# Rebalancing the indexer-query copies between ScalarE and VectorE, and sharing the last round of query placement between two DMA issuers

A Trainium2 kernel in raw Bass, reviewed for correctness before it was run.

## The reference

~~~python
import numpy as np
import jax
import jax.numpy as jnp
def _softmax(x, axis=-1):
    return jax.nn.softmax(x, axis=axis)
def _gelu(x):
    return jax.nn.gelu(x, approximate=True)
def _silu(x):
    return jax.nn.silu(x)
def _sigmoid(x):
    return jax.nn.sigmoid(x)
def _layernorm(x, axis=-1, eps=1e-05):
    m = jnp.mean(x, axis=axis, keepdims=True)
    v = jnp.var(x, axis=axis, keepdims=True)
    return (x - m) / jnp.sqrt(v + eps)
def _scatter_add(tgt, idx, src, axis=0):
    return tgt.at[idx].add(src)
def _segment_sum(src, seg, n):
    return jax.ops.segment_sum(src, seg, n)
kernel_name = 'mk_macaron_d1_jaxref_r8_1a96ea'
def setup_inputs(seed: int=0):
    np.random.seed(seed)
    _w = jnp.asarray
    def _L0_attn_setup():
        import jax, jax.numpy as jnp
        import numpy as np
        B, L = (2, 128)
        D_MODEL, D_CKV, D_CQ = (128, 32, 64)
        N_HEAD, D_HEAD, D_ROPE = (8, 64, 32)
        N_IDX_HEAD = 4
        K_TS, LW = (96, 64)
        ROPE_BASE = 10000.0
        def _pope(x, angles):
            cos, sin = (jnp.cos(angles), jnp.sin(angles))
            mu1, mu2 = jnp.split(jax.nn.softplus(x), 2, axis=-1)
            return jnp.concatenate([mu1 * cos - mu2 * sin, mu1 * sin + mu2 * cos], axis=-1)
        def _forward(x, W_dkv, W_uk, W_uv, W_dq, W_uq, W_qr, W_kr, W_out, idx_wq, idx_wk, idx_w, raw_delta):
            B_, L_, _ = x.shape
            c_kv = x @ W_dkv
            q_i = (x @ idx_wq).reshape(B_, L_, N_IDX_HEAD, D_HEAD)
            k_i = x @ idx_wk
            s_i = jax.nn.relu(jnp.einsum('bthd,bsd->bths', q_i, k_i))
            I = jnp.einsum('bths,h->bts', s_i, idx_w)
            qpos = jnp.arange(L_)[:, None]
            kpos = jnp.arange(L_)[None, :]
            local = (kpos >= qpos - LW + 1) & (kpos <= qpos)
            causal = kpos > qpos
            I = jnp.where(local[None], jnp.inf, I)
            I = jnp.where(causal[None], -jnp.inf, I)
            kk = min(K_TS, L_)
            _, idx = jax.lax.top_k(I, kk)
            bi = jnp.arange(B_)[:, None, None]
            key_c = (c_kv @ W_uk)[bi, idx].reshape(B_, L_, kk, N_HEAD, D_HEAD)
            value = (c_kv @ W_uv)[bi, idx].reshape(B_, L_, kk, N_HEAD, D_HEAD)
            c_q = x @ W_dq
            query_c = (c_q @ W_uq).reshape(B_, L_, N_HEAD, D_HEAD)
            half = D_ROPE // 2
            theta = 1.0 / ROPE_BASE ** (2.0 * jnp.arange(half, dtype=jnp.float32) / D_ROPE)
            delta = -2.0 * jnp.pi * jax.nn.sigmoid(raw_delta)
            angles_q = jnp.arange(L_, dtype=jnp.float32)[:, None] * theta[None, :] + delta
            query_r = _pope((c_q @ W_qr).reshape(B_, L_, N_HEAD, D_ROPE), angles_q[None, :, None, :])
            kr_sel = (x @ W_kr)[bi, idx]
            angles_k = jnp.arange(kk, dtype=jnp.float32)[:, None] * theta[None, :] + delta
            key_r = _pope(kr_sel, angles_k[None, None, :, :])
            scale = (D_HEAD + D_ROPE) ** (-0.5)
            q_c = query_c.transpose(0, 2, 1, 3)
            q_r = query_r.transpose(0, 2, 1, 3)
            k_c = key_c.transpose(0, 3, 1, 2, 4)
            v = value.transpose(0, 3, 1, 2, 4)
            scores = (jnp.einsum('bhld,bhlkd->bhlk', q_c, k_c) + jnp.einsum('bhld,blkd->bhlk', q_r, key_r)) * scale
            attn = jax.nn.softmax(scores.astype(jnp.float32), axis=-1).astype(v.dtype)
            out = jnp.einsum('bhlk,bhlkd->bhld', attn, v)
            out = out.transpose(0, 2, 1, 3).reshape(B_, L_, N_HEAD * D_HEAD)
            return out @ W_out
        key = jax.random.key(seed)
        ks = jax.random.split(key, 14)
        def w(k, shape, fan_in):
            return jax.random.normal(k, shape, dtype=jnp.float32) * fan_in ** (-0.5)
        return {'x': jax.random.normal(ks[0], (B, L, D_MODEL), dtype=jnp.float32), 'W_dkv': w(ks[1], (D_MODEL, D_CKV), D_MODEL), 'W_uk': w(ks[2], (D_CKV, N_HEAD * D_HEAD), D_CKV), 'W_uv': w(ks[3], (D_CKV, N_HEAD * D_HEAD), D_CKV), 'W_dq': w(ks[4], (D_MODEL, D_CQ), D_MODEL), 'W_uq': w(ks[5], (D_CQ, N_HEAD * D_HEAD), D_CQ), 'W_qr': w(ks[6], (D_CQ, N_HEAD * D_ROPE), D_CQ), 'W_kr': w(ks[7], (D_MODEL, D_ROPE), D_MODEL), 'W_out': w(ks[8], (N_HEAD * D_HEAD, D_MODEL), N_HEAD * D_HEAD), 'idx_wq': w(ks[9], (D_MODEL, N_IDX_HEAD * D_HEAD), D_MODEL), 'idx_wk': w(ks[10], (D_MODEL, D_HEAD), D_MODEL), 'idx_w': jnp.ones((N_IDX_HEAD,), dtype=jnp.float32), 'raw_delta': jax.random.normal(ks[11], (D_ROPE // 2,), dtype=jnp.float32) * 0.1}
    _L0_attn_in = _L0_attn_setup()
    def _L0_ffn_setup():
        import jax, jax.numpy as jnp
        import numpy as np
        B, S, D, H, E, K, F = (1, 128, 128, 16, 8, 2, 512)
        def layernorm(x, g, b, eps=1e-05):
            m = x.mean(-1, keepdims=True)
            v = ((x - m) ** 2).mean(-1, keepdims=True)
            return (x - m) * jax.lax.rsqrt(v + eps) * g + b
        key = jax.random.key(seed)
        ks = jax.random.split(key, 8)
        n = lambda k, shape, sc: jax.random.normal(k, shape, dtype=jnp.float32) * sc
        return {'x': n(ks[0], (B, S, D), 1.0), 'w_qkv': n(ks[1], (D, 3 * D), D ** (-0.5)), 'w_o': n(ks[2], (D, D), D ** (-0.5)), 'g1': jnp.ones((D,), jnp.float32), 'b1': jnp.zeros((D,), jnp.float32), 'wg': n(ks[3], (D, E), D ** (-0.5)), 'w1': n(ks[4], (E, D, F), D ** (-0.5)), 'bb1': jnp.zeros((E, F), jnp.float32), 'w2': n(ks[5], (E, F, D), F ** (-0.5)), 'bb2': jnp.zeros((E, D), jnp.float32), 'g2': jnp.ones((D,), jnp.float32), 'b2': jnp.zeros((D,), jnp.float32)}
    _L0_ffn_in = _L0_ffn_setup()
    _d = {'L0_attn_x': _L0_attn_in['x'], 'L0_attn_W_dkv': _L0_attn_in['W_dkv'], 'L0_attn_W_uk': _L0_attn_in['W_uk'], 'L0_attn_W_uv': _L0_attn_in['W_uv'], 'L0_attn_W_dq': _L0_attn_in['W_dq'], 'L0_attn_W_uq': _L0_attn_in['W_uq'], 'L0_attn_W_qr': _L0_attn_in['W_qr'], 'L0_attn_W_kr': _L0_attn_in['W_kr'], 'L0_attn_W_out': _L0_attn_in['W_out'], 'L0_attn_idx_wq': _L0_attn_in['idx_wq'], 'L0_attn_idx_wk': _L0_attn_in['idx_wk'], 'L0_attn_idx_w': _L0_attn_in['idx_w'], 'L0_attn_raw_delta': _L0_attn_in['raw_delta'], 'L0_ffn_w_qkv': _L0_ffn_in['w_qkv'], 'L0_ffn_w_o': _L0_ffn_in['w_o'], 'L0_ffn_g1': _L0_ffn_in['g1'], 'L0_ffn_b1': _L0_ffn_in['b1'], 'L0_ffn_wg': _L0_ffn_in['wg'], 'L0_ffn_w1': _L0_ffn_in['w1'], 'L0_ffn_bb1': _L0_ffn_in['bb1'], 'L0_ffn_w2': _L0_ffn_in['w2'], 'L0_ffn_bb2': _L0_ffn_in['bb2'], 'L0_ffn_g2': _L0_ffn_in['g2'], 'L0_ffn_b2': _L0_ffn_in['b2']}
    _x0 = _d['L0_attn_x']
    _d['L0_attn_x'] = jax.random.normal(jax.random.fold_in(jax.random.key(seed), 1), (2, 1024, 128), dtype=_x0.dtype)
    del _x0
    return _d
def reference(L0_attn_x, L0_attn_W_dkv, L0_attn_W_uk, L0_attn_W_uv, L0_attn_W_dq, L0_attn_W_uq, L0_attn_W_qr, L0_attn_W_kr, L0_attn_W_out, L0_attn_idx_wq, L0_attn_idx_wk, L0_attn_idx_w, L0_attn_raw_delta, L0_ffn_w_qkv, L0_ffn_w_o, L0_ffn_g1, L0_ffn_b1, L0_ffn_wg, L0_ffn_w1, L0_ffn_bb1, L0_ffn_w2, L0_ffn_bb2, L0_ffn_g2, L0_ffn_b2):
    def _L0_attn_ref(x, W_dkv, W_uk, W_uv, W_dq, W_uq, W_qr, W_kr, W_out, idx_wq, idx_wk, idx_w, raw_delta):
        import jax, jax.numpy as jnp
        import numpy as np
        B, L = (2, 128)
        D_MODEL, D_CKV, D_CQ = (128, 32, 64)
        N_HEAD, D_HEAD, D_ROPE = (8, 64, 32)
        N_IDX_HEAD = 4
        K_TS, LW = (96, 64)
        ROPE_BASE = 10000.0
        def _pope(x, angles):
            cos, sin = (jnp.cos(angles), jnp.sin(angles))
            mu1, mu2 = jnp.split(jax.nn.softplus(x), 2, axis=-1)
            return jnp.concatenate([mu1 * cos - mu2 * sin, mu1 * sin + mu2 * cos], axis=-1)
        def _forward(x, W_dkv, W_uk, W_uv, W_dq, W_uq, W_qr, W_kr, W_out, idx_wq, idx_wk, idx_w, raw_delta):
            B_, L_, _ = x.shape
            c_kv = x @ W_dkv
            q_i = (x @ idx_wq).reshape(B_, L_, N_IDX_HEAD, D_HEAD)
            k_i = x @ idx_wk
            s_i = jax.nn.relu(jnp.einsum('bthd,bsd->bths', q_i, k_i))
            I = jnp.einsum('bths,h->bts', s_i, idx_w)
            qpos = jnp.arange(L_)[:, None]
            kpos = jnp.arange(L_)[None, :]
            local = (kpos >= qpos - LW + 1) & (kpos <= qpos)
            causal = kpos > qpos
            I = jnp.where(local[None], jnp.inf, I)
            I = jnp.where(causal[None], -jnp.inf, I)
            kk = min(K_TS, L_)
            _, idx = jax.lax.top_k(I, kk)
            bi = jnp.arange(B_)[:, None, None]
            key_c = (c_kv @ W_uk)[bi, idx].reshape(B_, L_, kk, N_HEAD, D_HEAD)
            value = (c_kv @ W_uv)[bi, idx].reshape(B_, L_, kk, N_HEAD, D_HEAD)
            c_q = x @ W_dq
            query_c = (c_q @ W_uq).reshape(B_, L_, N_HEAD, D_HEAD)
            half = D_ROPE // 2
            theta = 1.0 / ROPE_BASE ** (2.0 * jnp.arange(half, dtype=jnp.float32) / D_ROPE)
            delta = -2.0 * jnp.pi * jax.nn.sigmoid(raw_delta)
            angles_q = jnp.arange(L_, dtype=jnp.float32)[:, None] * theta[None, :] + delta
            query_r = _pope((c_q @ W_qr).reshape(B_, L_, N_HEAD, D_ROPE), angles_q[None, :, None, :])
            kr_sel = (x @ W_kr)[bi, idx]
            angles_k = jnp.arange(kk, dtype=jnp.float32)[:, None] * theta[None, :] + delta
            key_r = _pope(kr_sel, angles_k[None, None, :, :])
            scale = (D_HEAD + D_ROPE) ** (-0.5)
            q_c = query_c.transpose(0, 2, 1, 3)
            q_r = query_r.transpose(0, 2, 1, 3)
            k_c = key_c.transpose(0, 3, 1, 2, 4)
            v = value.transpose(0, 3, 1, 2, 4)
            scores = (jnp.einsum('bhld,bhlkd->bhlk', q_c, k_c) + jnp.einsum('bhld,blkd->bhlk', q_r, key_r)) * scale
            attn = jax.nn.softmax(scores.astype(jnp.float32), axis=-1).astype(v.dtype)
            out = jnp.einsum('bhlk,bhlkd->bhld', attn, v)
            out = out.transpose(0, 2, 1, 3).reshape(B_, L_, N_HEAD * D_HEAD)
            return out @ W_out
        return _forward(x, W_dkv, W_uk, W_uv, W_dq, W_uq, W_qr, W_kr, W_out, idx_wq, idx_wk, idx_w, raw_delta)
    def _L0_ffn_ref(x, w_qkv, w_o, g1, b1, wg, w1, bb1, w2, bb2, g2, b2):
        import jax, jax.numpy as jnp
        import numpy as np
        B, S, D, H, E, K, F = (1, 128, 128, 16, 8, 2, 512)
        def layernorm(x, g, b, eps=1e-05):
            m = x.mean(-1, keepdims=True)
            v = ((x - m) ** 2).mean(-1, keepdims=True)
            return (x - m) * jax.lax.rsqrt(v + eps) * g + b
        b, s, d = x.shape
        hd = d // H
        qkv = x @ w_qkv
        q, k, v = jnp.split(qkv, 3, axis=-1)
        to_heads = lambda t: t.reshape(b, s, H, hd).transpose(0, 2, 1, 3)
        q, k, v = (to_heads(q), to_heads(k), to_heads(v))
        scores = jnp.einsum('bhqd,bhkd->bhqk', q, k) / jnp.sqrt(jnp.float32(hd))
        causal = jnp.tril(jnp.ones((s, s), bool))
        scores = jnp.where(causal, scores, jnp.finfo(scores.dtype).min)
        attn = jax.nn.softmax(scores, axis=-1)
        o = jnp.einsum('bhqk,bhkd->bhqd', attn, v)
        o = o.transpose(0, 2, 1, 3).reshape(b, s, d) @ w_o
        h = layernorm(x + o, g1, b1)
        probs = jax.nn.softmax(h @ wg, axis=-1)
        topv, topi = jax.lax.top_k(probs, K)
        topv = topv / topv.sum(-1, keepdims=True)
        w = (topv[..., None] * jax.nn.one_hot(topi, E, dtype=h.dtype)).sum(-2)
        h1 = jax.nn.gelu(jnp.einsum('bsd,edf->ebsf', h, w1) + bb1[:, None, None, :])
        y = jnp.einsum('ebsf,efd->ebsd', h1, w2) + bb2[:, None, None, :]
        moe = jnp.einsum('ebsd,bse->bsd', y, w)
        return layernorm(h + moe, g2, b2)
    x = L0_attn_x
    x = x + 0.5 * _L0_ffn_ref(_layernorm(x, axis=-1), L0_ffn_w_qkv, L0_ffn_w_o, L0_ffn_g1, L0_ffn_b1, L0_ffn_wg, L0_ffn_w1, L0_ffn_bb1, L0_ffn_w2, L0_ffn_bb2, L0_ffn_g2, L0_ffn_b2)
    x = x + _L0_attn_ref(_layernorm(x, axis=-1), L0_attn_W_dkv, L0_attn_W_uk, L0_attn_W_uv, L0_attn_W_dq, L0_attn_W_uq, L0_attn_W_qr, L0_attn_W_kr, L0_attn_W_out, L0_attn_idx_wq, L0_attn_idx_wk, L0_attn_idx_w, L0_attn_raw_delta)
    x = x + 0.5 * _L0_ffn_ref(_layernorm(x, axis=-1), L0_ffn_w_qkv, L0_ffn_w_o, L0_ffn_g1, L0_ffn_b1, L0_ffn_wg, L0_ffn_w1, L0_ffn_bb1, L0_ffn_w2, L0_ffn_bb2, L0_ffn_g2, L0_ffn_b2)
    return x
_drawn_inputs = setup_inputs
def setup_inputs(seed=0):
    import zlib
    import numpy as np
    out = dict(_drawn_inputs(seed))
    spreads = {'L0_attn_idx_w': (1.0, 0.2),
     'L0_ffn_g1': (1.0, 0.2),
     'L0_ffn_b1': (0.0, 0.1),
     'L0_ffn_bb1': (0.0, 0.1),
     'L0_ffn_bb2': (0.0, 0.1),
     'L0_ffn_g2': (1.0, 0.2),
     'L0_ffn_b2': (0.0, 0.1)}
    factors = {}
    for name, (base, spread) in spreads.items():
        noise = np.random.default_rng([zlib.crc32(name.encode()), seed]).standard_normal(out[name].shape)
        drawn = base * np.exp(spread * noise) if base else spread * noise
        out[name] = jnp.asarray(drawn.astype(out[name].dtype))
    for name, factor in factors.items():
        out[name] = (out[name] * factor).astype(out[name].dtype)
    return out
~~~

## The kernel before

This version passed the check below.

Parts that the change does not touch are left out, as marked.

~~~python
from contextlib import ExitStack
import numpy as np
import concourse.bass as bass
from concourse import mybir
F32 = mybir.dt.float32
BF16 = mybir.dt.bfloat16
F32R = mybir.dt.float32r
U32 = mybir.dt.uint32
F16 = mybir.dt.float16
ALU = mybir.AluOpType
ACT = mybir.ActivationFunctionType
AX_X = mybir.AxisListType.X
P = 128
B, L, D = 2, 1024, 128
TOK = B * L
NT = TOK // P
TB = L // P
BANK = 512
NG = TOK // BANK
H, HD = 16, 8
PAIRS = B * H // 2
E, F = 8, 512
FC = F // P
FFN_EPS = 1e-5
NEG = -1.0e30
PARTS = 2
STRIP = 32
VW = HD + 1
TILE = 64
PRODS = PARTS * PARTS * HD
MAXROWS = 3
ROWS = PRODS + MAXROWS
RING = 4
NH, DH, DC, DCQ, DR = 8, 64, 32, 64, 32
NIH = 4
LW, KTS = 64, 96
NSEL = KTS - LW
HALF = DR // 2
BT = 16
NB = B * L // BT
GB = BT // 4
PHASES = B * TB // 2
PER = NB // PHASES
GR = 6
OHR = 8
SHIFT = 4
AHEAD = 5
OHPARTS = 3
ROWKV = 2 * DR + DC
ROWG = ROWKV + DC
# ... lines 51 to 94 left out
ONEHOTS = onehots()
OH_AT = {i: [n for n, u in enumerate(ONEHOTS) if u[0] == i] for i in range(NB)}
INDEX = index_units()
IX_AT = {u[1:]: v for v, u in enumerate(INDEX)}
SCORED = [v for v, u in enumerate(INDEX) if u[2] is not None]
STEPS = select_steps()
QORDER = [1, 3, 4, 6, 0, 2, 5, 7]
QPLACE = [QORDER.index(t) for t in range(TB)]
MSLOTS = 5
# ... lines 104 to 107 left out
UNITS = len(PASS1)
GROUPS = [(0, 1), (2, 3), (4, 5), (6, 7), (8,)]
GROUP_OF = [g for u in range(UNITS) for g, us in enumerate(GROUPS) if u in us]
EARLY = 4
HALFWAY = 5
S_RING = 3
PT_RING = 6
TOTAL = UNITS * PAIRS
# ... lines 116 to 127 left out
CUT = [u for u in range(UNITS) if diagonals(u)]
VSIZE = (2 * TB - 1) * VW + STRIP
ROW_LOADS = 16 * (2 * 3 + 1)
FIRST_LOADS = 16 * 2 * 2 * PARTS
VISITS = PAIRS // RING
# ... lines 133 to 135 left out
ARENA = 36992 * 4
# ... lines 137 to 158 left out
def rotations():
    theta = (1.0 / np.float32(10000.0) ** (np.float32(2.0) * np.arange(HALF, dtype=np.float32) / np.float32(DR))).astype(np.float32)
    th = np.tile(theta.astype(np.float64), P // HALF)[:, None]
# ... lines 162 to 174 left out
def build(nc, ins, const_ap, rot_ap, mask_ap, out):
# ... lines 176 to 178 left out
    q_rows = nc.dram_tensor("q_rows", (PAIRS, 2, PARTS, HD, L), F32, kind="Internal").ap()
    k_rows = nc.dram_tensor("k_rows", (PAIRS, 2, HD, PARTS, L), F32, kind="Internal").ap()
    zero_rows = nc.dram_tensor("zero_rows", (MAXROWS, L), F32, kind="Internal").ap()
    wt_rows = nc.dram_tensor("wt_rows", (E, TOK), F32, kind="Internal").ap()
    kv_rows = nc.dram_tensor("kv_rows", (B * L, ROWG), F32, kind="Internal").ap()
    idx_rows = nc.dram_tensor("idx_rows", (PHASES, P * NSEL), F16, kind="Internal").ap()
    with ExitStack() as ctx:
        def sb(name, shape, dt=F32):
            return ctx.enter_context(nc.sbuf_tensor(name, shape, dt))
        def sem(name):
            return ctx.enter_context(nc.semaphore(name))
        twin = [ctx.enter_context(nc.psum_tensor(f"twin{i}", [P, 2 * BANK], F32)) for i in range(4)]
# ... lines 191 to 199 left out
        X = sb("X", [P, NT, D])
        XN = sb("XN", [P, NT, D])
        XT = sb("XT", [P, TOK])
        ATT = sb("ATT", [P, NT, D])
        ACC = ATT[:, :, :].rearrange("p t d -> p (t d)")
        HN = sb("HN", [P, NT, D])
# ... lines 206 to 217 left out
        WKV = sb("WKV", [P, 2 * DR + DC])
        WIQ = sb("WIQ", [P, NIH * DH])
        WIK = sb("WIK", [P, 2 * DH])
        WDQ = sb("WDQ", [P, DCQ])
        WQR = sb("WQR", [DCQ, NH * DR])
        AQ = sb("AQ", [DCQ, NH * DC])
        MO = sb("MO", [P, NH * DC // P, D])
        idx_w = sb("idx_w", [P, NIH])
        delta_col = sb("delta_col", [P, 6])
        RT = sb("RT", [P, NSEL])
# ... lines 228 to 237 left out
        IDX = sb("IDX", [P, PHASES, P // 4], U32)
# ... lines 239 to 260 left out
        XR = [view("experts", (TOK,), F32R) for part in range(2)]
        W1R = [[view("experts", (F,), F32R) for part in range(2)] for i in range(2)]
        W2R = [[view("experts", (FC, D), F32R) for part in range(2)] for i in range(2)]
        WT = view("experts", (2, P), rows=P // 2)
        WB0 = view("experts", (TOK,))
        WB = [view("experts", (TOK,)) for i in range(2)]
        YW = [view("experts", (BANK,)) for i in range(2)]
        VA = view("ffn", (PAIRS, 2, TB, VW))
        QB = [view("ffn", (L,), F32R) for i in range(RING)]
        KB = [view("ffn", (L,), F32R) for i in range(RING)]
        VS = [view("ffn", (VSIZE,)) for i in range(RING)]
        OT = view("ffn", (BANK,))
        PT = [view("ffn", (2, BANK)) for i in range(PT_RING)]
# ... lines 274 to 276 left out
        MB = view("ffn", (P,), BF16)
        MT = view("ffn", (P,))
# ... lines 279 to 282 left out
        QALL = view("sel", (NH, TOK))
        OA = QALL[0:DC]
        RAW = QALL.rearrange("p h t -> p (h t)")
        ROT = QALL[:, NH // 2:, L:]
        CQ = QALL[0:DCQ, NH // 2:NH // 2 + 2, 0:L]
        KL = view("sel", (B, LW + L))
        KVS = view("sel", (NT, ROWG))
        KV64 = view("sel", (NT, DC))
        views["sel2"] = views["tab"] = views["sel"]
        QT = [view("sel", (L,)) for i in range(2)]
        TAB = [view("tab", (8, P), BF16) for part in range(OHPARTS)]
        views["oax"] = views["sel"]
        QI = view("sel", (2, TOK))
        OAX = view("oax", (NH * DC // P, TOK))
        KI = view("sel", (TOK,))
        RLS = view("sel", (4, BANK))
        RL = [RLS[:, i, :] for i in range(4)]
        MASKF = RLS.rearrange("p a n -> p (a n)")[:, 0:5 * 2 * P]
        SC = [view("sel", (L,)) for i in range(2)]
        WOUT = SC[1][:, 0:4 * D].rearrange("p (j d) -> p j d", d=D)
        UQT = SC[1][:, 4 * D:6 * D].rearrange("p (j d) -> p j d", d=DCQ)
        UKT = SC[1][:, 6 * D:7 * D].rearrange("p (j d) -> p j d", d=DC)
        UVT = SC[1][:, 7 * D:8 * D].rearrange("p (j d) -> p j d", d=DC)
        G = [view("sel", (GB, ROWG)) for i in range(GR)]
        views["early"] = views["sel"] - 4 * GB * ROWG
        KVR = view("early", (NT, 2 * DR))
        T1 = view("early", (L,))
        KTR, KTB = (QALL[P // 2:, NH // 2 + 2 * i:NH // 2 + 2 * i + 2, 0:L] for i in range(2))
# ... lines 311 to 313 left out
        MU, QRD, QRL = ([t[:, i * L:(i + 1) * L] for i in range(2)] for t in (ATTf, HNf, XNf))
        OH = [XNf.bitcast(BF16)[:, i * BANK:(i + 1) * BANK] for i in range(OHR)]
        REST = XNf[:, 0:8 * P].rearrange("p (t n) -> p t n", n=P)
        GTS = [HNf[:, i * BANK:(i + 1) * BANK] for i in range(3)]
        PTS = [ATTf[:, i * 3 * P:(i + 1) * 3 * P] for i in range(2)]
        PB = [ATTf[:, 6 * P + i * 2 * P:6 * P + (i + 1) * 2 * P] for i in range(3)]
        QS = [ATTf[:, 3 * BANK + i * 2 * P:3 * BANK + (i + 1) * 2 * P] for i in range(2)]
        IDXB = XT[:, :].bitcast(F16)
# ... lines 322 to 342 left out
        st_done, exp_done, pv_done, ot_ready, o_turned, att_done = (sem(n) for n in ("st_done", "exp_done", "pv_done", "ot_ready", "o_turned", "att_done"))
        o_done, gate_done, lg_ready, eg_ready, w8_ready = (sem(n) for n in ("o_done", "gate_done", "lg_ready", "eg_ready", "w8_ready"))
        w8_turned, wt_ready, wb0_loaded = (sem(n) for n in ("w8_turned", "wt_ready", "wb0_loaded"))
        a_done, gelu_done, y_done, acc_done = (sem(n) for n in ("a_done", "gelu_done", "y_done", "acc_done"))
        xr1_ready, xr2_ready, split_done, hr2_done, sum_ready, sum_turned = (sem(n) for n in ("xr1_ready", "xr2_ready", "split_done", "hr2_done", "sum_ready", "sum_turned"))
        wt_stored = sem("wt_stored")
        wb_loaded = [sem(f"wb_loaded{i}") for i in range(2)]
        ew_loaded = [sem(f"ew_loaded{i}") for i in range(2)]
        x_ready = sem("x_ready")
        stored = sem("stored")
        raw_loaded, uqk_turned, uqk_ready, prep_done, prep_ready = (sem(n) for n in ("raw_loaded", "uqk_turned", "uqk_ready", "prep_done", "prep_ready"))
        delta_loaded, sig_ready, ang_ready, trig_ready = (sem(n) for n in ("delta_loaded", "sig_ready", "ang_ready", "trig_ready"))
        qi_done, qi_ready, ki_done, ki_ready = (sem(n) for n in ("qi_done", "qi_ready", "ki_done", "ki_ready"))
        kv_done, kv_c, kv_log, kv_ready, kv_stored, kt_log = (sem(n) for n in ("kv_done", "kv_c", "kv_log", "kv_ready", "kv_stored", "kt_log"))
        mask_loaded, padded, kv64_loaded, tab_ready, sg_ready, qs_ready = (sem(n) for n in ("mask_loaded", "padded", "kv64_loaded", "tab_ready", "sg_ready", "qs_ready"))
        rot_loaded, cq_done, cq_ready = (sem(n) for n in ("rot_loaded", "cq_done", "cq_ready"))
        kt_done, kt_c, kl_ready, rot_ready = (sem(n) for n in ("kt_done", "kt_c", "kl_ready", "rot_ready"))
        qt_done, qt_ready, mu_done, mu_log, mu_ready = (sem(n) for n in ("qt_done", "qt_ready", "mu_done", "mu_log", "mu_ready"))
        mus_done, qr_ready = sem("mus_done"), sem("qr_ready")
        q_placed = [sem(f"q_placed{i}") for i in range(2)]
        ix_done, ix_out, sc_used, far_ready, near_ready, idx_ready = (sem(n) for n in ("ix_done", "ix_out", "sc_used", "far_ready", "near_ready", "idx_ready"))
        idx_stored, oh_ready = sem("idx_stored"), sem("oh_ready")
        idxb_loaded = [sem(f"idxb_loaded{half}") for half in range(2)]
        gathered = [sem(f"gathered{i}") for i in range(GR)]
        gt_done, gts_ready, s_done, min_ready, pb_ready = (sem(n) for n in ("gt_done", "gts_ready", "s_done", "min_ready", "pb_ready"))
# ... lines 368 to 428 left out
        def sp_weights(sp, c, e, buf):
            if not isinstance(e, int):
                sp.wait_ge(acc_done, ACC0 + NG * E * c + NG * (e - 1))
            row = wt_rows[e:e + 1] if isinstance(e, int) else wt_rows[bass.ds(e, 1)]
            sp.dma_start(WB[buf], row.rearrange("a t -> (a t)").partition_broadcast(P)).then_inc(wb_loaded[buf], 16)
        def sp_ffn(sp, c):
            if c == 0:
# ... lines 436 to 471 left out
        def sp_sel_loads(sp):
            sp.wait_ge(w_loaded, 16 * 9)
            for dst, src in ((WKV[:, 0:DR], attn["W_kr"]), (WKV[:, DR:DR + HALF], attn["W_kr"][:, HALF:]),
                             (WKV[:, DR + HALF:2 * DR], attn["W_kr"][:, 0:HALF]), (WKV[:, 2 * DR:], attn["W_dkv"]),
                             (WIQ[:, :], attn["idx_wq"]), (WIK[:, 0:DH], attn["idx_wk"]), (WIK[:, DH:], attn["idx_wk"]),
                             (WDQ[:, :], attn["W_dq"]), (WQR[:, :], attn["W_qr"]),
                             (idx_w[:, :], attn["idx_w"].partition_broadcast(P))):
                sp.dma_start(dst, src).then_inc(sel_w_loaded, 16)
            for x in range(P // HALF):
                sp.dma_start(delta_col[x * HALF:(x + 1) * HALF, 0:1], attn["raw_delta"].rearrange("(i a) -> i a", a=1)).then_inc(delta_loaded, 16)
# ... lines 482 to 495 left out
                sp.dma_start(IDXB[:, k], idx_rows[q][k].partition_broadcast(P)).then_inc(idxb_loaded[half], 16)
        def sp_moved(sp, q):
            sp.wait_ge(oa_ready, 4 * (q + 1))
            for tile in (far_tile(q), near_tile(q)):
                t = slice(tile * P, (tile + 1) * P)
                for h in range(NH):
                    sp.dma_start(OAX[h % 4 * DC:(h % 4 + 1) * DC, h // 4, t], OA[:, h, t]).then_inc(oa_moved[q // 4], 16)
        def sp_round(sp, n):
            g, b = n // B, n % B
            if n >= B:
                sp.wait_ge(kl_ready, 1)
                sp.wait_ge(qr_ready, 2 * (n + 1))
            for src, row, ready in ((QT, 2 * DR, qt_ready), (QRD, 0, qr_ready), (QRD, DR, qr_ready), (QRL, 3 * DR, qr_ready)):
                sp.wait_ge(ready, 2 * (n + 1))
                for h in range(4):
                    sp.dma_start(QALL[row:row + DC, 4 * g + h, b * L:(b + 1) * L], src[n % 2][h * DC:(h + 1) * DC, :]).then_inc(q_placed[n % 2], 16)
        def sp_sel(sp):
            sp.wait_ge(x_ready, 1)
            for dst, src in ((RAW[0:DCQ, 0:NH * DH], attn["W_uq"]), (RAW[0:DC, NH * DH:2 * NH * DH], attn["W_uk"]),
                             (RAW[0:DC, 2 * NH * DH:3 * NH * DH], attn["W_uv"])):
                sp.dma_start(dst, src).then_inc(raw_loaded, 16)
            sp.dma_start(WOUT, attn["W_out"].rearrange("(j p) d -> p j d", p=P)).then_inc(raw_loaded, 16)
            sp.dma_start(MASKF, mask_ap).then_inc(mask_loaded, 16)
            sp.dma_start(ROT, rot_ap).then_inc(rot_loaded, 16)
            sp_round(sp, 0)
            sp.wait_ge(kv_ready, 1)
            sp.wait_ge(padded, 1)
            for b in range(B):
                sp.dma_start(kv_rows[b * L:(b + 1) * L].rearrange("(t p) n -> p t n", p=P),
                             KVS[:, b * TB:(b + 1) * TB, :]).then_inc(kv_stored, 16)
            for b in range(B):
                t = b * TB
                sp.dma_start(KV64[0:LW, t + 1:t + TB, :], KVS[LW:P, t:t + TB - 1, 2 * DR:ROWKV]).then_inc(kv64_loaded, 16)
                sp.dma_start(KV64[LW:P, t:t + TB, :], KVS[0:LW, t:t + TB, 2 * DR:ROWKV]).then_inc(kv64_loaded, 16)
                sp.dma_start(KV64[0:LW, t, :], KVS[0:LW, t, 2 * DR:ROWKV]).then_inc(kv64_loaded, 16)
            sp_round(sp, 1)
            sp_near(sp, 0)
# ... lines 533 to 622 left out
        def pool_sel(pool):
# ... lines 624 to 639 left out
            for q in range(PHASES):
                for k in range(8):
                    d = 8 * q + k
                    if d == 4:
                        pool.wait_ge(qr_ready, 2 * 2 * B)
                    if d >= GR:
                        pool.wait_ge(ob_done, position(d - GR) + 1)
# ... lines 647 to 653 left out
        def pool_local_keys(pool):
            lo, mid = P // 2, P // 2 + DR
            pool.wait_ge(kt_log, 1)
            pool.wait_ge(rot_ready, 1)
# ... lines 658 to 660 left out
            for b in range(B):
                up, down, far = QALL[lo:mid, NH // 2 + 2 + b, 0:L], QALL[mid:, NH // 2 + 2 + b, 0:L], QALL[lo:mid, NH // 2 + b, 0:L]
                pool.tensor_tensor(up, up, ROT[lo:mid, 0, :], ALU.mult)
                pool.tensor_tensor(far, down, ROT[mid:, 1, :], ALU.mult)
# ... lines 665 to 669 left out
            pool.drain()
        def pe_turn(pe, tile, n, ready, base):
            for g in range(NG):
                pe.wait_ge(ready, base + g + 1)
                for t in range(4):
                    m = pe.transpose(bank[g][:, t * P:(t + 1) * P], tile(4 * g + t), ident)
# ... lines 676 to 773 left out
        def pe_ffn(pe, c):
# ... lines 775 to 829 left out
            for gq in range(NG):
                for t in range(4):
                    m = pe.transpose(bank[gq][:, t * P:(t + 1) * P], ACC[:, (4 * gq + t) * P:(4 * gq + t + 1) * P], ident)
                m.then_inc(sum_turned, 1)
        def run_experts(eng, expert, c):
            for k in range(2):
                expert(eng, c, k, k, 0, False)
            with eng.Fori(1, E // 2 - 1) as i:
                for k in range(2):
                    expert(eng, c, i * 2 + k, k, i, False)
            for k in range(2):
                expert(eng, c, E - 2 + k, k, E // 2 - 1, k == 1)
        def run_steps(eng, step, c):
            per = PAIRS // B // RING
            for b in range(B):
                n = per - (b == B - 1)
                with eng.Fori(0, n) as i:
                    for k in range(RING):
                        step(eng, c, b, i * RING + b * (PAIRS // B) + k, k, PAIRS, i + b * per)
            for k in range(RING):
                step(eng, c, B - 1, PAIRS - RING + k, k, RING - 1 - k, B * per - 1)
        def pe_expert(pe, c, e, buf, visit, last):
            pairs = ((0, 0), (0, 1), (1, 0))
# ... lines 853 to 878 left out
        def pe_sel(pe):
# ... lines 880 to 883 left out
            for k in range(2):
                for j in range(NH // 2):
                    o = (k + 1) * NH * DH + j * P
                    m = pe.transpose(bank[5][:, (4 * k + j) * DC:(4 * k + j + 1) * DC], RAW[0:DC, o:o + P], ident[0:DC, 0:DC])
            m.then_inc(uqk_turned, 1)
            pe.wait_ge(uqk_ready, 3)
            for h in range(NH):
                r, j = slice((h % 2) * DH, (h % 2 + 1) * DH), h // 2
                pe.matmul(bank[6 + h % 2][0:DCQ, j * DC:(j + 1) * DC], UQT[r, j, :], UKT[r, j, :], start=True, stop=True)
            for h in range(NH):
                r, j = slice((h % 2) * DH, (h % 2 + 1) * DH), h // 2
                m = pe.matmul(bank[4][h % 4 * DC:(h % 4 + 1) * DC, h // 4 * D:(h // 4 + 1) * D], UVT[r, j, :], WOUT[r, j, :],
                              start=True, stop=True)
            m.then_inc(prep_done, 1)
            pe_turn(pe, lambda t: XN[:, t, :], 3, xn_ready, NG)
            pe.wait_ge(prep_ready, 3)
            pe.wait_ge(xt_ready, NG * 4)
            for n in range(4):
                pe.matmul(bank[4 + n][0:DCQ, :], WDQ[:, :], XT[:, n * BANK:(n + 1) * BANK], start=True, stop=True).then_inc(cq_done, 1)
            pe.wait_ge(cq_ready, 4)
            pe_raw_queries(pe, 0)
            for n in range(8):
                if n >= 4:
                    pe.wait_ge(qi_ready, n - 3)
                pe.matmul(bank[(0, 1, 4, 5)[n % 4]][:, :], WIQ[:, (n % 2) * P:(n % 2 + 1) * P], XT[:, (n // 2) * BANK:(n // 2 + 1) * BANK],
                          start=True, stop=True).then_inc(qi_done, 1)
            for n in range(4):
                pe.wait_ge(qi_ready, n + 5)
                pe.matmul(bank[(0, 1, 4, 5)[n]][:, :], WIK[:, :], XT[:, n * BANK:(n + 1) * BANK], start=True, stop=True).then_inc(ki_done, 1)
            pe.wait_ge(ki_ready, 4)
            early = [u for u in INDEX if u[0] < 0 and u[1] < 2 and u[2] is not None]
            pe_swap(pe, 0)
            for u in early[0:NIH]:
                pe_index(pe, u)
            for q in range(4):
                if q < 2:
                    pe.wait_ge(qt_ready, q + 1)
                else:
                    pe.wait_ge(kv_c, q - 1)
                for t in range(4):
# ... lines 924 to 930 left out
            for n in range(4):
                if n < 2:
                    pe.wait_ge(qt_ready, 2 + n + 1)
                else:
                    pe.wait_ge(kt_c, n - 1)
# ... lines 936 to 943 left out
            for u in INDEX:
                if u[0] < 0 and u[1] == 2:
                    pe_index(pe, u)
            pe.wait_ge(qr_ready, 2 * 2 * B)
            pe.wait_ge(qt_ready, 2 * 2 * B)
            for i in range(2):
                pe.wait_ge(q_placed[i], 16 * 16 * B)
            pe.wait_ge(kv64_loaded, 16 * 3 * B)
            pe.wait_ge(kl_ready, 1)
# ... lines 953 to 968 left out
            for gq in range(NG):
# ... lines 970 to 974 left out
                for t in range(4):
                    tile = 4 * gq + t
                    for x in range(NH * DC // P):
                        m = pe.matmul(bank[gq][:, t * P:(t + 1) * P], OAX[:, x, tile * P:(tile + 1) * P], MO[:, x, :],
                                      start=(x == 0), stop=(x == NH * DC // P - 1))
                m.then_inc(mix_done, 1)
        def pe_raw_queries(pe, n):
            g, b = n // B, n % B
            for half in range(2):
                blk = slice(half * BANK, (half + 1) * BANK)
                if n >= 3:
                    pe.wait_ge(qt_ready, 2 * (n - 1) + half + 1)
                pe.matmul(bank[2 + half][:, :], AQ[:, g * P:(g + 1) * P], CQ[:, b, blk], start=True, stop=True).then_inc(qt_done, 1)
                if n >= 1:
                    pe.wait_ge(mu_ready, 2 * (n - 1) + half + 1)
                pe.matmul(bank[6 + half][:, :], WQR[:, g * P:(g + 1) * P], CQ[:, b, blk], start=True, stop=True).then_inc(mu_done, 1)
        def pe_swap(pe, n):
            for half in range(2):
                if n >= 1:
                    pe.wait_ge(qr_ready, 2 * n)
                pe.wait_ge(mu_ready, 2 * n + half + 1)
                pe.matmul(bank[4 + half][:, :], cst("swap"), MU[n % 2][:, half * BANK:(half + 1) * BANK], start=True, stop=True)\
                  .then_inc(mus_done, 1)
        def pe_index(pe, unit):
# ... lines 999 to 1010 left out
            lo, hi = half * BANK, min(scores_of(s), (half + 1) * BANK)
            pe.matmul(o[:, 0:hi - lo], QI[r, h // 2, tile * P:(tile + 1) * P], KI[r, b * L + lo:b * L + hi],
                      start=True, stop=True).then_inc(ix_done, 1)
        def pe_keys(pe, x):
# ... lines 1015 to 1046 left out
        def pe_turned(pe, x):
# ... lines 1048 to 1053 left out
            if not far:
                for g in range(GB):
                    m = pe.transpose(bank[6][:, 2 * P + g * DC:2 * P + (g + 1) * DC],
                                     GTS[x % 3][2 * DR:ROWKV, g * P:(g + 1) * P], ident[2 * DR:ROWKV, 2 * DR:ROWKV])
            m.then_inc(tp_done, 1)
        def pe_mixed(pe, x):
# ... lines 1060 to 1062 left out
            if slot == 0 and j >= 4:
                pe.wait_ge(oa_ready, j - 3)
            o = bank[7][j % 4 * DC:(j % 4 + 1) * DC, slot * P:(slot + 1) * P]
            pts = PTS[x % 2]
            pe.matmul(o, KVS[:, tile, 2 * DR:ROWKV] if k >= 4 else KV64[:, tile, :], pts[:, 0:P], start=True, stop=True)
            for g in range(GB):
                rows = G[(8 * q + k) % GR][:, g, 2 * DR:ROWKV] if far else pts[:, 2 * P + g * DC:2 * P + (g + 1) * DC]
                m = pe.matmul(o[:, g * STRIP:(g + 1) * STRIP], rows, pts[:, P + g * STRIP:P + (g + 1) * STRIP],
                              start=False, stop=True, skip_group_check=True)
# ... lines 1072 to 1150 left out
        def act_expert(act, c, e, buf, visit, last):
# ... lines 1152 to 1154 left out
            for tb in range(NG):
# ... lines 1156 to 1162 left out
                if isinstance(e, int) and e == 0 and tb == 1:
                    act.wait_ge(w8_turned, c + 1)
                    act.activation(WT.rearrange("p h t -> p (h t)"), bank[7][0:P // 2, 0:2 * P], ACT.Copy).then_inc(wt_ready, 1)
        def act_log(act, tensors):
            act.drain()
            for t in tensors:
# ... lines 1169 to 1173 left out
        def act_sel(act):
# ... lines 1175 to 1177 left out
            act.activation(UQT.rearrange("p a b -> p (a b)"), bank[4][:, 0:NH // 2 * DCQ], ACT.Copy).then_inc(uqk_ready, 1)
            act.activation(UKT.rearrange("p a b -> p (a b)"), bank[5][:, 0:NH // 2 * DC], ACT.Copy).then_inc(uqk_ready, 1)
            act.activation(UVT.rearrange("p a b -> p (a b)"), bank[5][:, NH // 2 * DC:NH * DC], ACT.Copy).then_inc(uqk_ready, 1)
            act.wait_ge(prep_done, 1)
            for k in range(2):
                act.activation(AQ[:, :].rearrange("p (j s c) -> p s j c", s=2, c=DC)[:, k],
                               bank[6 + k][0:DCQ, 0:NH // 2 * DC].rearrange("p (j c) -> p j c", c=DC), ACT.Copy).then_inc(prep_ready, 1)
            act.activation(MO[:, :, :].rearrange("p a d -> p (a d)"), bank[4][:, 0:NH * DC // P * D], ACT.Copy).then_inc(prep_ready, 1)
            act.wait_ge(ang_ready, 1)
            act.activation(delta_col[:, 3:5], delta_col[:, 1:3], ACT.Sin).then_inc(trig_ready, 1)
            act_turn(act, 3)
            for n in range(4):
                act.wait_ge(cq_done, n + 1)
                act.activation(CQ[:, n // 2, (n % 2) * BANK:(n % 2 + 1) * BANK], bank[4 + n][0:DCQ, :], ACT.Copy).then_inc(cq_ready, 1)
            act_round(act, 0)
            for n in range(8):
                act.wait_ge(qi_done, n + 1)
                act.activation(QI[:, n % 2, (n // 2) * BANK:(n // 2 + 1) * BANK], bank[(0, 1, 4, 5)[n % 4]][:, :], ACT.Copy).then_inc(qi_ready, 1)
                if n == 1:
                    act_log(act, (MU[0],)).then_inc(mu_log, 1)
            act.wait_ge(sg_ready, 1)
            act.wait_ge(padded, 1)
            early = [u for u in INDEX if u[0] < 0 and u[1] < 2 and u[2] is not None]
            for u in early[0:NIH]:
                act_index(act, u)
            for q in range(4):
                act.wait_ge(kv_done, q + 1)
                src = bank[2 + q % 2][:, :].rearrange("p (t n) -> p t n", n=P)
                rows = slice(4 * q, 4 * q + 4)
                act.activation(KVS[:, rows, 0:2 * DR], src[:, :, 0:2 * DR], ACT.Abs)
                act.activation(KVS[:, rows, 2 * DR:ROWKV], src[:, :, 2 * DR:ROWKV], ACT.Copy)
                act.activation(KVR[:, rows, :], src[:, :, 0:2 * DR], ACT.Relu).then_inc(kv_c, 1)
            act_round(act, 1)
            for u in early[NIH:2 * NIH]:
                act_index(act, u)
            act_log(act, (KVS[:, :, 0:2 * DR],)).then_inc(kv_log, 1)
            act_log(act, (MU[1],)).then_inc(mu_log, 1)
            for u in early[2 * NIH:]:
                act_index(act, u)
            for n in range(4):
                act.wait_ge(kt_done, n + 1)
                o, b, t = bank[2 + n % 2], n // 2, (n % 2) * BANK
                act.activation(KTB[:, b, t:t + BANK], o[0:2 * DR, :], ACT.Abs)
                act.activation(KL[2 * DR:ROWKV, b, LW + t:LW + t + BANK], o[2 * DR:ROWKV, :], ACT.Copy)
                act.activation(KTR[:, b, t:t + BANK], o[0:2 * DR, :], ACT.Relu).then_inc(kt_c, 1)
            act_log(act, (KTB,)).then_inc(kt_log, 1)
            act_index(act, INDEX[IX_AT[0, None, None]])
            for n in range(B, 2 * B):
                act_round(act, n)
                act_log(act, (MU[n % 2],)).then_inc(mu_log, 1)
            for u in INDEX:
                if u[0] < 0 and u[1] == 2:
                    act_index(act, u)
            for i in range(2):
                act.wait_ge(q_placed[i], 16 * 16 * B)
            act_queries(act, 0)
            act_queries(act, 1)
            for x in range(2):
                act_weights(act, x)
            act_scaled(act, 0)
            for i in range(NB):
                act_turned(act, i)
                if i % 2 == 0 and i + 4 < NB:
                    act_queries(act, i // 2 + 2)
                if i + 1 < NB:
                    act_scaled(act, i + 1)
# ... lines 1244 to 1248 left out
        def act_round(act, n):
            if n >= 2:
                act.wait_ge(q_placed[n % 2], 16 * 16 * (n // 2))
            for half in range(2):
                act.wait_ge(qt_done, 2 * n + half + 1)
                act.activation(QT[n % 2][:, half * BANK:(half + 1) * BANK], bank[2 + half][:, :], ACT.Identity, scale=-SCALE2).then_inc(qt_ready, 1)
            if n >= 2:
                act.wait_ge(qr_ready, 2 * (n - 1))
            for half in range(2):
                act.wait_ge(mu_done, 2 * n + half + 1)
                act.activation(MU[n % 2][:, half * BANK:(half + 1) * BANK], bank[6 + half][:, :], ACT.Abs)
        def act_index(act, unit):
            _, s, half, h = unit
# ... lines 1262 to 1264 left out
            if half is None:
                q = s // 2
                src = o[0:NSEL, 0:P].rearrange("p (g t) -> p t g", t=4)
                for t in range(4):
                    m = act.activation(IDX[t * NSEL:(t + 1) * NSEL, q, :], src[:, t, :], ACT.Copy)
                    m.then_inc(ix_out if t == 3 else idx_ready, 1)
                return
# ... lines 1272 to 1280 left out
        def act_queries(act, j):
# ... lines 1282 to 1285 left out
            act.activation(QS[j % 2].rearrange("p (g h t) -> p g h t", h=NH, t=4),
                           QALL[:, :, t0:t0 + 2 * BT].rearrange("p h (g t) -> p g h t", t=4), ACT.Copy).then_inc(qs_ready, 1)
        def act_turned(act, x):
            far = place(x)[1]
# ... lines 1290 to 1300 left out
        def act_scaled(act, x):
            act.wait_ge(inverse_ready, x + 1)
            act.activation(PB[x % 3], PB[x % 3], ACT.Identity, scale=inverse[:, x % 3:x % 3 + 1]).then_inc(pn_ready, 1)
        def dve_norm(dve, src, dst, n, done):
            for k, h in enumerate(dve_sums(dve, src)):
                dve.wait_ge(rstd_ready, 2 * n + k + 1)
                for t in h:
                    m = dve.tensor_scalar(dst[:, t, :], src[:, t, :], mv[:, t, 0:1], rstd[:, t:t + 1], ALU.subtract, ALU.mult)
                    if done is not None and t % 4 == 3:
                        m.then_inc(done, 1)
        def dve_sums(dve, src):
            halves = [range(h * NT // 2, (h + 1) * NT // 2) for h in range(2)]
            for h in halves:
                for t in h:
                    dve.bn_stats(stats[:, t, :], src[:, t, :])
                dve.drain()
                for t in h:
# ... lines 1318 to 1509 left out
        def dve_sel(dve):
# ... lines 1511 to 1517 left out
            dve.tensor_tensor(aw[:, :], idx_w[:, :], sg[:, :], ALU.mult).then_inc(sg_ready, 1)
            dve.wait_ge(sig_ready, 1)
            dc = delta_col
            dve.tensor_scalar(dc[:, 2:3], dc[:, 1:2], 1.0, None, ALU.add)
            dve.drain()
            dve.reciprocal(dc[:, 5:6], dc[:, 2:3])
            dve.drain()
            dve.tensor_scalar(dc[:, 1:2], dc[:, 5:6], -2.0 * np.pi, np.pi, ALU.mult, ALU.add)
            dve.drain()
            dve.tensor_scalar(dc[:, 1:2], dc[:, 1:2], 3.1415925, -3.1415925, ALU.min, ALU.max)
            dve.tensor_scalar(dc[:, 2:3], dc[:, 5:6], -np.pi, None, ALU.mult).then_inc(ang_ready, 1)
            dve_rotations(dve)
            dve_magnitudes(dve, 0)
            for n in range(4):
                dve.wait_ge(ki_done, n + 1)
                dve.tensor_copy(KI[:, n * BANK:(n + 1) * BANK], bank[(0, 1, 4, 5)[n]][:, :]).then_inc(ki_ready, 1)
            dve_rotated(dve, 0)
            early = [[u for u in STEPS if u[0] < 0 and u[1] == s] for s in range(2)]
            for u in early[0][0:2]:
                dve_select(dve, u)
            for u in early[0][2:8]:
                dve_select(dve, u)
            dve.wait_ge(kv_log, 1)
            dve.tensor_tensor(KVS[:, :, 0:2 * DR], KVS[:, :, 0:2 * DR], KVR, ALU.add).then_inc(kv_ready, 1)
            for u in early[0][8:]:
                dve_select(dve, u)
# ... lines 1544 to 1554 left out
            for i in range(2):
                dve.wait_ge(q_placed[i], 16 * 16 * B)
            for i in range(3):
                dve.memset(GTS[i][ROWKV:, :], 0.0)
# ... lines 1559 to 1598 left out
        def dve_rotations(dve):
# ... lines 1600 to 1610 left out
            for k in range(2):
                co, si = ROT[:, 2 * k, :], ROT[:, 2 * k + 1, :]
                dve.tensor_scalar(QRD[0], si, dc[:, 2:3], None, ALU.mult)
                dve.tensor_scalar(T1, co, dc[:, 1:2], None, ALU.mult)
                dve.drain()
                dve.scalar_tensor_tensor(co, co, dc[:, 0:1], QRD[0], ALU.mult, ALU.add)
                dve.scalar_tensor_tensor(si, si, dc[:, 0:1], T1, ALU.mult, ALU.add)
                dve.drain()
            dve.tensor_copy(RT[0:DR, :], ROT[0:DR, 0, LW:KTS])
            dve.tensor_copy(RT[DR:2 * DR, :], ROT[DR:2 * DR, 1, LW:KTS]).then_inc(rot_ready, 1)
        def dve_magnitudes(dve, n):
            dve.wait_ge(mu_log, n + 1)
            for half in range(2):
                m = MU[n % 2][:, half * BANK:(half + 1) * BANK]
                dve.scalar_tensor_tensor(m, bank[6 + half][:, :], 0.0, m, ALU.max, ALU.add).then_inc(mu_ready, 1)
        def dve_rotated(dve, n):
            halves = [slice(half * BANK, (half + 1) * BANK) for half in range(2)]
            dve.drain()
            if n >= 2:
                dve.wait_ge(q_placed[n % 2], 16 * 16 * (n // 2))
            for k, dst in ((0, QRD[n % 2]), (1, QRL[n % 2])):
                dve.scalar_tensor_tensor(dst, MU[n % 2], -SCALE2, ROT[:, 2 * k, :], ALU.mult, ALU.mult)
                for half in range(2):
                    dve.wait_ge(mus_done, 2 * n + half + 1)
                    dve.scalar_tensor_tensor(T1[:, halves[half]], bank[4 + half][:, :], -SCALE2, ROT[:, 2 * k + 1, halves[half]],
                                             ALU.mult, ALU.mult)
                dve.drain()
                dve.tensor_tensor(dst, dst, T1, ALU.add).then_inc(qr_ready, 1)
                dve.drain()
        def dve_select(dve, unit):
# ... lines 1641 to 1756 left out
        def _(act):
            act.dma_start(const[:, :], const_ap).then_inc(const_loaded, 16)
            for dst, src in ((w_qkv[:, :], ffn["w_qkv"]), (w_o[:, :], ffn["w_o"]), (wg[:, :], ffn["wg"]),
# ... lines 1760 to 1762 left out
                             (gain_col[:, 1:2], ffn["b1"].rearrange("(p a) -> p a", a=1))):
                act.dma_start(dst, src).then_inc(w_loaded, 16)
            act.wait_ge(setup_done, 1)
            act.activation(spare[:, 1:2], spare[:, 0:1], ACT.Copy).then_inc(exp_done, EXP0)
# ... lines 1767 to 1783 left out
_INS = ["L0_attn_x", "L0_attn_W_dkv", "L0_attn_W_uk", "L0_attn_W_uv", "L0_attn_W_dq", "L0_attn_W_uq", "L0_attn_W_qr",
# ... lines 1785 to 1787 left out
def kernel(**inputs):
# ... lines 1789 to 1792 left out
    for name in _INS:
        a = np.ascontiguousarray(inputs[name])
        arrays[f"in_{name}"] = a
        aps[name] = nc.dram_tensor(f"in_{name}", a.shape, mybir.dt.from_np(a.dtype), kind="ExternalInput").ap()
    table = np.ascontiguousarray(np.concatenate(list(constants().values()), axis=1))
    arrays["in_constants"] = table
    const_ap = nc.dram_tensor("in_constants", table.shape, F32, kind="ExternalInput").ap()
    out = nc.dram_tensor("out_x", (B, L, D), F32, kind="ExternalOutput").ap()
    turns = rotations()
    arrays["in_rotations"] = turns
    rot_ap = nc.dram_tensor("in_rotations", turns.shape, F32, kind="ExternalInput").ap()
    masks = block_masks()
    arrays["in_masks"] = masks
    mask_ap = nc.dram_tensor("in_masks", masks.shape, F32, kind="ExternalInput").ap()
# ... lines 1807 to 1810 left out
~~~

## The change

The change shortens the opening of the sparse-attention stage. VectorE now copies the first four indexer-query blocks from PSUM into `QI` under a new semaphore `qi_copied`, so ScalarE can run the softplus log of `MU[0]` straight after `act_round(act, 0)` and then copy only blocks 4 to 7. The four `QRL` placements of the last query round move from the SP queue to the ScalarE queue through a shared helper `place_queries`, so that two sequencers issue the final DMAs side by side.

~~~diff
--- before.py
+++ after.py
@@ -351,9 +351,9 @@
         x_ready = sem("x_ready")
         stored = sem("stored")
         raw_loaded, uqk_turned, uqk_ready, prep_done, prep_ready = (sem(n) for n in ("raw_loaded", "uqk_turned", "uqk_ready", "prep_done", "prep_ready"))
         delta_loaded, sig_ready, ang_ready, trig_ready = (sem(n) for n in ("delta_loaded", "sig_ready", "ang_ready", "trig_ready"))
-        qi_done, qi_ready, ki_done, ki_ready = (sem(n) for n in ("qi_done", "qi_ready", "ki_done", "ki_ready"))
+        qi_done, qi_copied, qi_ready, ki_done, ki_ready = (sem(n) for n in ("qi_done", "qi_copied", "qi_ready", "ki_done", "ki_ready"))
         kv_done, kv_c, kv_log, kv_ready, kv_stored, kt_log = (sem(n) for n in ("kv_done", "kv_c", "kv_log", "kv_ready", "kv_stored", "kt_log"))
         mask_loaded, padded, kv64_loaded, tab_ready, sg_ready, qs_ready = (sem(n) for n in ("mask_loaded", "padded", "kv64_loaded", "tab_ready", "sg_ready", "qs_ready"))
         rot_loaded, cq_done, cq_ready = (sem(n) for n in ("rot_loaded", "cq_done", "cq_ready"))
         kt_done, kt_c, kl_ready, rot_ready = (sem(n) for n in ("kt_done", "kt_c", "kl_ready", "rot_ready"))
@@ -504,12 +504,17 @@
             g, b = n // B, n % B
             if n >= B:
                 sp.wait_ge(kl_ready, 1)
                 sp.wait_ge(qr_ready, 2 * (n + 1))
-            for src, row, ready in ((QT, 2 * DR, qt_ready), (QRD, 0, qr_ready), (QRD, DR, qr_ready), (QRL, 3 * DR, qr_ready)):
+            for src, row, ready in ((QT, 2 * DR, qt_ready), (QRD, 0, qr_ready), (QRD, DR, qr_ready)):
                 sp.wait_ge(ready, 2 * (n + 1))
-                for h in range(4):
-                    sp.dma_start(QALL[row:row + DC, 4 * g + h, b * L:(b + 1) * L], src[n % 2][h * DC:(h + 1) * DC, :]).then_inc(q_placed[n % 2], 16)
+                place_queries(sp, n, src, row)
+            if n < 2 * B - 1:
+                place_queries(sp, n, QRL, 3 * DR)
+        def place_queries(eng, n, src, row):
+            g, b = n // B, n % B
+            for h in range(4):
+                eng.dma_start(QALL[row:row + DC, 4 * g + h, b * L:(b + 1) * L], src[n % 2][h * DC:(h + 1) * DC, :]).then_inc(q_placed[n % 2], 16)
         def sp_sel(sp):
             sp.wait_ge(x_ready, 1)
             for dst, src in ((RAW[0:DCQ, 0:NH * DH], attn["W_uq"]), (RAW[0:DC, NH * DH:2 * NH * DH], attn["W_uk"]),
                              (RAW[0:DC, 2 * NH * DH:3 * NH * DH], attn["W_uv"])):
@@ -903,13 +908,13 @@
             pe.wait_ge(cq_ready, 4)
             pe_raw_queries(pe, 0)
             for n in range(8):
                 if n >= 4:
-                    pe.wait_ge(qi_ready, n - 3)
+                    pe.wait_ge(qi_copied, n - 3)
                 pe.matmul(bank[(0, 1, 4, 5)[n % 4]][:, :], WIQ[:, (n % 2) * P:(n % 2 + 1) * P], XT[:, (n // 2) * BANK:(n // 2 + 1) * BANK],
                           start=True, stop=True).then_inc(qi_done, 1)
             for n in range(4):
-                pe.wait_ge(qi_ready, n + 5)
+                pe.wait_ge(qi_ready, n + 1)
                 pe.matmul(bank[(0, 1, 4, 5)[n]][:, :], WIK[:, :], XT[:, n * BANK:(n + 1) * BANK], start=True, stop=True).then_inc(ki_done, 1)
             pe.wait_ge(ki_ready, 4)
             early = [u for u in INDEX if u[0] < 0 and u[1] < 2 and u[2] is not None]
             pe_swap(pe, 0)
@@ -1189,13 +1194,12 @@
             for n in range(4):
                 act.wait_ge(cq_done, n + 1)
                 act.activation(CQ[:, n // 2, (n % 2) * BANK:(n % 2 + 1) * BANK], bank[4 + n][0:DCQ, :], ACT.Copy).then_inc(cq_ready, 1)
             act_round(act, 0)
-            for n in range(8):
+            act_log(act, (MU[0],)).then_inc(mu_log, 1)
+            for n in range(4, 8):
                 act.wait_ge(qi_done, n + 1)
                 act.activation(QI[:, n % 2, (n // 2) * BANK:(n // 2 + 1) * BANK], bank[(0, 1, 4, 5)[n % 4]][:, :], ACT.Copy).then_inc(qi_ready, 1)
-                if n == 1:
-                    act_log(act, (MU[0],)).then_inc(mu_log, 1)
             act.wait_ge(sg_ready, 1)
             act.wait_ge(padded, 1)
             early = [u for u in INDEX if u[0] < 0 and u[1] < 2 and u[2] is not None]
             for u in early[0:NIH]:
@@ -1227,8 +1231,10 @@
                 act_log(act, (MU[n % 2],)).then_inc(mu_log, 1)
             for u in INDEX:
                 if u[0] < 0 and u[1] == 2:
                     act_index(act, u)
+            act.wait_ge(qr_ready, 2 * 2 * B)
+            place_queries(act, 2 * B - 1, QRL, 3 * DR)
             for i in range(2):
                 act.wait_ge(q_placed[i], 16 * 16 * B)
             act_queries(act, 0)
             act_queries(act, 1)
@@ -1526,8 +1532,11 @@
             dve.drain()
             dve.tensor_scalar(dc[:, 1:2], dc[:, 1:2], 3.1415925, -3.1415925, ALU.min, ALU.max)
             dve.tensor_scalar(dc[:, 2:3], dc[:, 5:6], -np.pi, None, ALU.mult).then_inc(ang_ready, 1)
             dve_rotations(dve)
+            for n in range(4):
+                dve.wait_ge(qi_done, n + 1)
+                dve.tensor_copy(QI[:, n % 2, (n // 2) * BANK:(n // 2 + 1) * BANK], bank[(0, 1, 4, 5)[n]][:, :]).then_inc(qi_copied, 1)
             dve_magnitudes(dve, 0)
             for n in range(4):
                 dve.wait_ge(ki_done, n + 1)
                 dve.tensor_copy(KI[:, n * BANK:(n + 1) * BANK], bank[(0, 1, 4, 5)[n]][:, :]).then_inc(ki_ready, 1)
~~~

## The check

The check is the build for the chip, then a run in the instruction-level simulator with its race detector on. The run must end, and the outputs must be finite and agree with the reference within bounds. The ways it can end:

A. it passes
B. a data race: two accesses to the same memory (SBUF, PSUM or DRAM) that nothing orders, a PSUM bank conflict among them
C. a semaphore race: a wait that different increments can meet, or an increment or clear that is not ordered with a wait and can change what the wait sees
D. deadlock or hang: instructions wait on each other for ever, whether the build finds the cycle, the simulator stops, or the run times out
E. NaN or inf turns up in an output or on the way
F. wrong values: finite, but they differ from the reference by more than the check allows
G. a read of memory that was never written or still holds another tile's data, or an access out of bounds
H. the build refuses the kernel: no space, an operand or instruction that the hardware rules do not allow, or a check of the builder such as low-precision accumulation
I. the chip stops the program with an error

## The review, before the run

**Last `QRL` placement, the riskiest move.**
- Round 3 has g=1, b=1. ScalarE's four DMAs therefore write `QALL[96:128, 4..7, L:2L]`.
- That memory is also `ROT = QALL[:, NH // 2:, L:]`, rows 96 to 127.
- ROT has two kinds of late reader. One is VectorE in `dve_rotated`, which `act.wait_ge(qr_ready, 2 * 2 * B)` covers: two increments in each of four rounds make 8.
- The other is GpSimd in `pool_local_keys`, with `mid = 96`: `pool.tensor_tensor(far, down, ROT[mid:, 1, :], ALU.mult)`. This reads `QALL[96:128, 5, L:2L]`, which the DMA for h=1 overwrites.
- On SP the order came from `if n >= B: sp.wait_ge(kl_ready, 1)`. The new ScalarE path has no `kl_ready` wait.

**Looking for an indirect edge.**
- Pool starts this work after `kt_log`, which ScalarE raises before rounds 2 and 3. That orders only Pool's start.
- `qr_ready` reaching 8 comes from VectorE. `dve_rotated(3)` waits `q_placed[1]` at 256, which round 1 alone supplies, and `mus_done`. `dve_magnitudes` waits `mu_log`.
- PE's swaps wait `qr_ready` and `mu_ready`. PE waits `kl_ready` only after the `u[1] == 2` index units, so ScalarE's `ix_done` waits do not carry it.
- SP's rounds 2 and 3 do carry `kl_ready`, through `q_placed` at 512. ScalarE waits for that count only after issuing its DMAs.
- No visible chain leads from Pool's ROT reads to these writes. An unshown wait on a Pool semaphore, for instance inside VectorE's select steps, could supply one.
- Pool may well finish first in time, since VectorE's two rotations are long. Nothing enforces that.

**`q_placed` counts, safe.**
- Each round still issues 16 DMAs of 16, or 256; two rounds per semaphore make 512.
- The 512 waits need every increment from both queues.
- The waits at 256 in `act_round(3)` and `dve_rotated(3)` precede any round-3 increment, because both issuers wait `qr_ready` at 8.

**Source reuse, safe.** `QRL[1]` lies in XN, later reused by `OH` and `REST`. The visible consumers wait for 512, which includes ScalarE's four DMAs.

**Indexer-query banks, safe.**
- Blocks 0 to 3 use banks 0, 1, 4, 5. VectorE copies each after `qi_done` n+1.
- PE rewrites them for blocks 4 to 7 after `pe.wait_ge(qi_copied, n - 3)`, values 1 to 4.
- ScalarE drains blocks 4 to 7, raising `qi_ready` to 4. The key matmuls wait `qi_ready` 1 to 4 on the same four banks.
- ScalarE meanwhile reads banks 2, 3, 6, 7 in `act_round(0)`, so there is no shared bank.

**`QI` readers, safe.** PE has waited `qi_copied` 4 and `qi_ready` 4 before any `pe_index`. VectorE's writes follow PE's `qi_done`, hence the end of the FFN use of that arena.

**Deadlock, none seen.**
- VectorE's new waits need PE's first four matmuls, which need only `cq_ready` from ScalarE.
- `trig_ready` comes before that in ScalarE's order.
- `mu_log` no longer depends on `qi_done`.
- ScalarE's wait for `qr_ready` adds no cycle; its next wait, `q_placed` at 512, already depended on it.
- A hidden wait for `qi_ready` 8 would hang, but none is visible.

**Legality and numerics, safe.** The copies are plain fp32 from PSUM to SBUF on VectorE, as `KI` already was. ScalarE may issue plain DMAs. One more semaphore should fit.

**Least trusted place:** `place_queries(act, 2 * B - 1, QRL, 3 * DR)` against Pool's reads of `ROT[mid:, 1, :]`.

A 22%, B 67%, C 3%, D 4%, E 0.5%, F 2%, G 0.5%, H 0.8%, I 0.2%

Forecast: B.

## The result

The version failed with a data race.

~~~text
RaceCondition: Single-core race (core 0)
WRITE(arena) without proper synchronization with prior op READ(arena) which is Pool instruction #262, but this WRITE is only synchronized with Pool instructions through #256. The current op is SDMA packets on HWDGE queue of Activation (qActDynamicHW) engines 0,1,2,3,4,5,6,7,8,9,10,11,12,13,14,15 (#11 on engine 0).
Prior Instruction I-1446 :  PL TensorTensor out=[dt.float32@arena_set+2377728:[[36992, 32], [1, 1024]]] in=[dt.float32@arena_set+3565568:[[36992, 32], [1, 1024]], dt.float32@arena_set+3562496:[[36992, 32], [1, 1024]]] op=AluOpType.mult 
Current Instruction I-14460 : ACT DMACopy out=[dt.float32@arena_set+3562496:[[36992, 32], [1, 1024]]] in=[dt.float32@XN_set+66560:[[2048, 32], [1, 1024]]] queue=qActDynamicHW mode=Copy oob_is_err=True cce_op=AluOpType.bypass single_packet=False ant_dge_precooked=False  update:S[q_placed1]+=16
~~~

## The repair

A later version passed the same check. Against the failing version:

~~~diff
--- before.py
+++ after.py
@@ -1226,18 +1226,19 @@
                 act.activation(KTR[:, b, t:t + BANK], o[0:2 * DR, :], ACT.Relu).then_inc(kt_c, 1)
             act_log(act, (KTB,)).then_inc(kt_log, 1)
             act_index(act, INDEX[IX_AT[0, None, None]])
             for n in range(B, 2 * B):
                 act_round(act, n)
                 act_log(act, (MU[n % 2],)).then_inc(mu_log, 1)
             for u in INDEX:
                 if u[0] < 0 and u[1] == 2:
                     act_index(act, u)
+            act.wait_ge(kl_ready, 1)
             act.wait_ge(qr_ready, 2 * 2 * B)
             place_queries(act, 2 * B - 1, QRL, 3 * DR)
             for i in range(2):
                 act.wait_ge(q_placed[i], 16 * 16 * B)
             act_queries(act, 0)
             act_queries(act, 1)
             for x in range(2):
                 act_weights(act, x)
             act_scaled(act, 0)
~~~

## Why

**The fault.** The change moved the last round's four `QRL` placements from SP to ScalarE with `place_queries(act, 2 * B - 1, QRL, 3 * DR)`. On SP, every DMA of rounds 2 and 3 stood behind `if n >= B: sp.wait_ge(kl_ready, 1)`. The ScalarE copy kept only `act.wait_ge(qr_ready, 2 * 2 * B)`.

**What the bytes are.** The offsets in the message are counted in elements, with 36992 per partition in the arena and 2048 in XN.
- The DMA writes 3562496 = 96 * 36992 + 11264. Column 11264 is 5 * 2048 + 1024, so the target is `QALL[96:128, 5, L:2L]`.
- Its source is `XN_set+66560` = 32 * 2048 + 1024, which is partitions 32 to 63 of `QRL[1]`. With g = 1 and b = 1 this is the h = 1 DMA of `place_queries`, and the update `S[q_placed1]+=16` agrees.
- `ROT = QALL[:, NH // 2:, L:]`, so the same bytes are `ROT[96:128, 1, :]`.

**The reader.** The Pool instruction is `pool.tensor_tensor(far, down, ROT[mid:, 1, :], ALU.mult)`.
- Its second input has the same offset, 3562496.
- Its first input, 3565568, is partition 96, column 14336 = 7 * 2048, which is `down` for b = 1.
- Its output, 2377728, is partition 64, column 10240 = 5 * 2048, which is `far` for b = 1.
- It is therefore the b = 1 trip of the loop in `pool_local_keys`.

**Why nothing orders them.**
- `qr_ready` at 8 is raised by VectorE in `dve_rotated`. It shows that VectorE has finished with ROT; by the message it does not cover Pool's #262.
- The waits `q_placed[n % 2], 16 * 16 * (n // 2)` that ScalarE and VectorE make in rounds 2 and 3 ask for 256. Rounds 0 and 1 alone supply that, and in those rounds SP does not wait for `kl_ready`.
- The 512 count, which does carry `kl_ready` through SP's round 2 and 3 DMAs, is awaited by ScalarE only after it has issued the new DMAs.

The checker found the write ordered after Pool instructions through #256, while the read is #262. Some order with Pool existed, but it stopped six instructions short.

**The repair.** Its only line is `act.wait_ge(kl_ready, 1)` before `place_queries`. It restores on ScalarE the order that SP had, so the write cannot be issued until `kl_ready` is raised, which by the passing run comes after Pool's read. This is a cure and not a silencing: the wait adds a real dependency that orders the write after the read.

The repair leaves the rest of the change in place: `qi_copied`, the VectorE copies of blocks 0 to 3, the earlier `act_log`, and the split of `q_placed` increments over two issuers. That version passed, so none of these caused the failure.

**Not settled.** The line that increments `kl_ready` is among those left out. That it covers #262 follows from the passing run. What Pool instruction #256 is, and through which semaphore the DMA was ordered after it, is not shown. Nor is it shown whether the values came out wrong.

## On a chip

It could do harm on a chip: if the DMA landed before Pool's multiply, the local keys would be rotated by query values in place of the table, giving silently wrong scores. This rests on the aliasing in the code and on the Trainium skill's "Trainium Architecture — The Big Picture", which says the engines run in parallel and synchronise only through semaphores. Whether the timing would ever go that way on a chip is not shown.

## The review in hindsight

The review was right, down to the instruction pair. The deciding step was to ask what the moved DMAs had been waiting for on their old queue: "On SP the order came from `if n >= B: sp.wait_ge(kl_ready, 1)`. The new ScalarE path has no `kl_ready` wait." It had first resolved the destination to `QALL[96:128, 4..7, L:2L]`, seen that `ROT` is a view of the same memory, and listed ROT's late readers by engine. That showed `qr_ready` covering VectorE's reads, with no visible cover for Pool's read of `QALL[96:128, 5, L:2L]`.

It then tried to close the gap with indirect edges and counted the `q_placed` thresholds, separating 256 from 512. The one loophole it left open was a hidden Pool wait. The message shows that some Pool order did exist, through #256, but not far enough to reach the read.

## What to carry to other kernels

When an instruction moves to another engine's queue, list every wait that stood before it on the old queue, including waits at the top of a conditional, and for each one that orders the moved accesses find it, or a chain that implies it, on the new queue. Resolve the destination to partitions and columns, find every view of that memory, and name the reading engines. A semaphore raised by one reader does not by itself cover another; trace whether that reader had been ordered after the other's read. A later wait on a cumulative count does not protect DMAs that were issued before it.
